# A change to a kernel

A Trainium2 kernel in Tile. Each change is traced through the code before it is run; then its result is given, and at the end why.

## The inputs

From the reference program:

~~~python
kernel_name = 'mk_gnn_preln_d1_gnn_r8_3109e3'
_drawn_inputs = setup_inputs
def setup_inputs(seed: int=0):
    np.random.seed(seed)
    _w = jnp.asarray
    def _rec_inputs():
        import jax
        import jax.numpy as jnp
        _gk = jax.random.key(seed)
        x = -0.0003713 + 1 * jax.random.normal(jax.random.fold_in(_gk, 1), (6250, 256), jnp.float32)
        _s = jax.random.randint(jax.random.fold_in(_gk, 2), (100000,), 0, 6250, jnp.int32)
        _d = jax.random.randint(jax.random.fold_in(_gk, 3), (100000,), 0, 6250, jnp.int32)
        _loop = jnp.arange(6250, dtype=jnp.int32)
        src = jnp.concatenate([_s, _d, _loop])
        dst = jnp.concatenate([_d, _s, _loop])
        _o = jnp.argsort(dst, stable=True)
        src = src[_o]
        dst = dst[_o]
        edge_attr_65 = 0.000166551 + 1.00014 * jax.random.normal(jax.random.fold_in(_gk, 11), (206250, 65), jnp.float32)
        return (x, src, dst, edge_attr_65)
    x, src, dst, edge_attr_65 = _rec_inputs()
    def _L0_gnn_setup():
        import jax, jax.numpy as jnp
        import numpy as np
        N_NODES = 6250
        N_EDGES = 100000
        D = 256
        F_EDGE = 64
        LN_EPS = 1e-05
        key = jax.random.key(seed)
        ks = jax.random.split(key, 12)
        s = 0.05
        return {'x': jax.random.normal(ks[0], (N_NODES, D), jnp.float32), 'edge_index': jax.random.randint(ks[1], (2, N_EDGES), 0, N_NODES, jnp.int64), 'edge_attr': jax.random.normal(ks[2], (N_EDGES, F_EDGE + 1), jnp.float32), 'W_e1': jax.random.normal(ks[3], (D, F_EDGE), jnp.float32) * s, 'b_e1': jnp.zeros((D,), jnp.float32), 'W_e2': jax.random.normal(ks[4], (D, D), jnp.float32) * s, 'b_e2': jnp.zeros((D,), jnp.float32), 'W_le': jax.random.normal(ks[5], (D, D), jnp.float32) * s, 'b_le': jnp.zeros((D,), jnp.float32), 'W_g1': jax.random.normal(ks[6], (D, D), jnp.float32) * s, 'b_g1': jnp.zeros((D,), jnp.float32), 'ln_g': jnp.ones((D,), jnp.float32), 'ln_b': jnp.zeros((D,), jnp.float32), 'W_g2': jax.random.normal(ks[7], (D, D), jnp.float32) * s, 'b_g2': jnp.zeros((D,), jnp.float32)}
    _L0_gnn_all = _L0_gnn_setup()
    _L0_gnn_in = {k: v for k, v in _L0_gnn_all.items() if k in ('W_e1', 'b_e1', 'W_e2', 'b_e2', 'W_le', 'b_le', 'W_g1', 'b_g1', 'ln_g', 'ln_b', 'W_g2', 'b_g2')}
    del _L0_gnn_all
    return {'x': x, 'src': src, 'dst': dst, 'edge_attr_65': edge_attr_65, 'L0_gnn_W_e1': _L0_gnn_in['W_e1'], 'L0_gnn_b_e1': _L0_gnn_in['b_e1'], 'L0_gnn_W_e2': _L0_gnn_in['W_e2'], 'L0_gnn_b_e2': _L0_gnn_in['b_e2'], 'L0_gnn_W_le': _L0_gnn_in['W_le'], 'L0_gnn_b_le': _L0_gnn_in['b_le'], 'L0_gnn_W_g1': _L0_gnn_in['W_g1'], 'L0_gnn_b_g1': _L0_gnn_in['b_g1'], 'L0_gnn_ln_g': _L0_gnn_in['ln_g'], 'L0_gnn_ln_b': _L0_gnn_in['ln_b'], 'L0_gnn_W_g2': _L0_gnn_in['W_g2'], 'L0_gnn_b_g2': _L0_gnn_in['b_g2']}
def setup_inputs(seed=0):
    import zlib
    import numpy as np
    out = dict(_drawn_inputs(seed))
    spreads = {'L0_gnn_b_e1': (0.0, 2.0),
     'L0_gnn_b_e2': (0.0, 0.445),
     'L0_gnn_b_le': (0.0, 0.1),
     'L0_gnn_b_g1': (0.0, 2.0),
     'L0_gnn_ln_g': (1.0, 0.2),
     'L0_gnn_ln_b': (0.0, 0.1),
     'L0_gnn_b_g2': (0.0, 0.1)}
    factors = {'edge_attr_65': 4.079, 'L0_gnn_W_e1': 4.893}
    for name, (base, spread) in spreads.items():
        noise = np.random.default_rng([zlib.crc32(name.encode()), seed]).standard_normal(out[name].shape)
        drawn = base * np.exp(spread * noise) if base else spread * noise
        out[name] = jnp.asarray(drawn.astype(out[name].dtype))
    for name, factor in factors.items():
        out[name] = (out[name] * factor).astype(out[name].dtype)
    return out
~~~

## The kernel

This version passes the check below. Parts that the changes do not touch are left out, as marked.

~~~python
from collections import deque
from contextlib import ExitStack
import concourse.bass as bass
import concourse.tile as tile
from concourse import mybir
from concourse.masks import make_identity, make_lower_triangular
from concourse._compat import with_exitstack
F32 = mybir.dt.float32
I32 = mybir.dt.int32
AF = mybir.ActivationFunctionType
ALU = mybir.AluOpType
AX = mybir.AxisListType
PSUM = bass.MemoryType.PSUM
DRAM = bass.MemoryType.DRAM
P = 128
N = 6250
D = 256
F = 64
E = 206250
EPS = 1e-5
NW = -(-N // P)
S = 4
L = 6
W = 32
GE = S * L * P
NF = E // GE
NB = NF * L + 1
NT = NB * S
NG = NF + 1
NP = -(-NB // 2)
FAR = NG - 2
# ... lines 32 to 46 stand in the diff
CH = 4
AHEAD = 10
CLEAR = 4
assert NP % 2 == 0 and DEG * N == E and NF * GE + S * P >= E
def group_of(b):
    return b // L
def blocks_of(g):
    return range(g * L, min((g + 1) * L, NB))
def windows_of(g):
    lo = (GE * g - MARGIN) // DEG
    hi = (GE * (g + 1) + MARGIN) // DEG
    return [w for w in range(NW) if w * P <= hi and (w + 1) * P > lo]
def groups_of(w):
    return [g for g in range(NG) if w in windows_of(g)]
def chunks():
    t = 0
    while t < NW:
# ... lines 64 to 75 left out
def gnn_kernel(ctx: ExitStack, tc: tile.TileContext, x, src_c, dst_c, dst_r, pol_c, raw_t, w_e1t, w_e2,
               w_let, w_g1t, w_g2t, vec_c, row_v, x_t, out):
    nc = tc.nc
    const = ctx.enter_context(tc.tile_pool(name="const", bufs=1))
    dram = ctx.enter_context(tc.tile_pool(name="dram", bufs=1, space=DRAM))
    hb_d = dram.tile([N, D], F32, name="hb_d")
# ... lines 82 to 93 left out
    we1_s = const.tile([P, D], F32, name="we1_s")
    wc_s = const.tile([P, 2, D], F32, name="wc_s")
    bc_s = const.tile([P, 2, D], F32, name="bc_s")
    src_s = const.tile([P, NT], I32, name="src_s")
    pol_s = const.tile([P, NT], F32, name="pol_s")
# ... lines 99 to 108 left out
    def behind(ins, other):
        if other is not None:
            tc.add_manual_dep(ins.ins, other.ins.name, mybir.DependencyInfo(
                mybir.DependencyClass.Sync, mybir.DependencyReason.DATA), reason="one wait for several")
    def apart_from(ins, *others):
        for other in others:
            if other is not None:
                tc.declare_no_dep(ins.ins, other.ins, reason="what is waited for has waited for it")
# ... lines 117 to 127 left out
    def finish_nodes(nd, ps, w, n):
# ... lines 129 to 171 left out
        def third(nT, xt):
            nT, a = nT
            po = ps()
            for c in range(2):
                z = nc.tensor.matmul(po[:n, 0, :], nT[:, c, :n], wg2_s[:, c, :], start=c == 0, stop=c == 1)
                if c == 0:
                    behind(z, a)
            ps.wrote(z)
            ot = nd.tile([P, D], F32, name="ot")
            ps.read(nc.vector.tensor_add(ot[:n], po[:n, 0, :], xt[:n]))
            for i, (a, b) in enumerate(spread_out(n)):
                eng = nc.scalar if i else nc.sync
                eng.dma_start(out=out[bass.ds(r + a, b - a), :], in_=ot[a:b])
        def load_x():
            xt = nd.tile([P, D], F32, name="xt3")
            for a, b in spread_out(n):
                nc.sync.dma_start(out=xt[a:b], in_=x[bass.ds(r + a, b - a), :])
            return xt
        def offset(xt):
            nc.vector.scalar_tensor_tensor(xt[:n], xt[:n], zero_c[:n], bg2_b[:n], op0=ALU.add, op1=ALU.add)
        return turn, first, second, third, load_x, offset
    NU = 2 * NB
    fast = ExitStack()
    fast.enter_context(tc.manual_schedule())
# ... lines 196 to 204 stand in the diff
        raw, fours, sel, e1, hg, msg, ms = {}, {}, {}, {}, {}, {}, {}
        pd = psd.tile([P, 2, D], F32, name="pd")
# ... lines 207 to 229 stand in the diff
            t, k = divmod(q, 2)
            if k == 0:
                fours[t] = ld.tile([P, 2, 512], F32, name="raw")
            raw[q] = fours[t][:, k, :]
            if q < 4:
                nc.sync.dma_start(out=raw[q], in_=raw_t[t, :, k, :])
            elif k == 0:
                nc.sync.dma_start(out=fours[t], in_=raw_t[t])
        def first_layer(q):
            bs = [b for b in (2 * q, 2 * q + 1) if b < NB]
            if not bs:
# ... lines 241 to 301 stand in the diff
            if not by_two(q):
                if q + 2 < NP:
                    first_layer(q + 2)
                sums(q == NP - 1)
                if q % 2 == 0:
                    load_pair(q + 4)
                    load_pair(q + 5)
            elif q % 2 == 0:
                sums(False)
                first_layer(q + 2)
# ... lines 312 to 319 stand in the diff
        nc.vector.memset(zero_c, 0.0)
        nc.vector.memset(ones, 1.0)
        nc.vector.memset(rs_s, 0.0)
        nc.vector.memset(nm_s, 0.0)
        for _ in range(9):
            nc.tensor.matmul(ps()[:, 0, :P], ones, ones, start=True, stop=True)
        make_identity(nc, ident)
        warm = const.tile([P, 1], F32, name="warm")
        nc.scalar.activation(warm, eps_t, AF.Sqrt, bias=eps_t)
        nc.scalar.dma_start(out=we1_s, in_=w_e1t)
        vecs = load("vecs", [P, 8], vec_c, nc.scalar)
        be1_s, be2_s, lng_s, lnb_s = (vecs[:, 2 * i:2 * i + 2] for i in range(4))
        src_0 = const.tile([P, 2 * RAW], I32, name="src_0")
        mv_0 = const.tile([P, 2 * RAW, 2], F32, name="mv_0")
        rs_0 = const.tile([P, 2 * RAW], F32, name="rs_0")
        nm_0 = const.tile([P, 2 * RAW], F32, name="nm_0")
        nc.scalar.dma_start(out=src_0, in_=src_c[:, :2 * RAW])
        load_pair(0)
        early = ExitStack()
# ... lines 339 to 350 left out
        for u in range(RAW):
            hg[u] = places[u]
            for i in range(2):
                nc.gpsimd.indirect_dma_start(
                    out=hg[u][:, i, :], out_offset=None, in_=x,
                    in_offset=bass.IndirectOffsetOnAxis(ap=src_0[:, 2 * u + i:2 * u + i + 1], axis=0))
# ... lines 357 to 359 left out
        with tc.tile_pool(name="p1", bufs=4) as p1, tc.tile_pool(name="p1x", bufs=11) as p1x:
# ... lines 361 to 366 left out
                    xts[k] = p1x.tile([P, CH, D], F32, name="xt")
# ... lines 368 to 380 left out
            def nodes_out(k):
# ... lines 382 to 385 left out
                xt = xts.pop(k)
# ... lines 387 to 394 left out
            def product():
# ... lines 396 to 404 left out
            def offset():
                pw = ps()
                for i in range(2):
                    for j in range(2):
                        nc.tensor.matmul(pw[:, i, :], be2_b[:, j, :], wle_s[:, j, :], start=j == 0, stop=j == 1)
                nc.scalar.activation(bc_s, pw, AF.Copy)
# ... lines 411 to 426 left out
            for k in range(len(parts) + 1):
                last = len(parts) - 1
# ... lines 429 to 507 left out
        def by_group(i, op):
            def step():
                nc.vector.tensor_reduce(far[:, i, :NF], dst_f[:, :full].rearrange("p (g r) -> p g r", r=L * S),
                                        axis=AX.X, op=op)
                nc.vector.tensor_reduce(far[:, i, NF:], dst_f[:, full:], axis=AX.X, op=op)
            return step
        def by_row(i, op):
            def step():
# ... lines 516 to 522 left out
        def verdict():
            nc.vector.scalar_tensor_tensor(far[:, 0, :], far[:, 0, :], float(DEG), mid, op0=ALU.mult, op1=ALU.subtract)
            nc.vector.scalar_tensor_tensor(far[:, 1, :], far[:, 1, :], -float(DEG), mid, op0=ALU.mult, op1=ALU.add)
            nc.vector.tensor_reduce(ends[:, 2:3], far.rearrange("p a b -> p (a b)"), axis=AX.X, op=ALU.max)
            nc.vector.tensor_scalar(bad[:, 0:1], ends[:, 0:1], float(W - 1), None, op0=ALU.is_gt)
            nc.vector.tensor_scalar(bad[:, 1:2], ends[:, 1:2], 0.0, None, op0=ALU.is_lt)
            nc.vector.tensor_scalar(bad[:, 2:3], ends[:, 2:3], float(GE // 2 + MARGIN), None, op0=ALU.is_gt)
            nc.vector.tensor_scalar(bad[:, 3:4], ends[:, 3:4], float(W), None, op0=ALU.is_lt)
        def count():
            pq = ps()
            nc.tensor.matmul(pq[:4, 0, 0:1], bad, ones[:, 0:1], start=True, stop=True)
            nc.vector.tensor_copy(bad4, pq[:4, 0, 0:1])
        def total():
            pq = ps()
            nc.tensor.matmul(pq[:1, 0, 0:1], bad4, ones[0:4, 0:1], start=True, stop=True)
            nc.vector.tensor_copy(bad_i, pq[:1, 0, 0:1])
        with tc.tile_pool(name="hg", bufs=1) as hg_p, tc.tile_pool(name="ms", bufs=4) as ms_p, \
                tc.tile_pool(name="sel2", bufs=6) as sel2_p, tc.tile_pool(name="ab", bufs=2) as ab_p, \
                tc.tile_pool(name="nh", bufs=2) as nh, tc.tile_pool(name="nd", bufs=3) as nd, \
# ... lines 542 to 583 stand in the diff
                    op1=ALU.is_equal)
            def piece():
                due_now = [s for s in steps if s[0] <= now][:1]
                if due_now:
                    steps.remove(due_now[0])
# ... lines 589 to 621 stand in the diff
                                         start=k == 0, stop=b == blocks_of(g)[-1])
# ... lines 623 to 631 stand in the diff
                    ms[g] = ms_p.tile([P, D], F32, name="ms")
                    if g != NG - 2:
                        nc.scalar.activation(ms[g], acc.pop(g), AF.Copy)
                    else:
                        nc.vector.tensor_copy(ms[g], acc.pop(g))
                    sel.pop(g)
                    if g < FAR:
                        soon(1, lambda: rows_out(g, 0))
                        soon(2, lambda: rows_out(g, 1))
# ... lines 641 to 648 stand in the diff
                            late[w] = node_work(w)
            def add_pairs(last=False):
                nonlocal summed
                whole_groups = []
# ... lines 653 to 666 stand in the diff
            todo = {}
            now = 0
# ... lines 669 to 674 stand in the diff
            def soon(n, fn):
                moves.setdefault(now + n, []).append(fn)
            def clear(w):
                if groups_of(w)[-1] < FAR:
                    wide = "(q r) i d -> q (r i d)"
                    nc.sync.dma_start(out=sum_d[w * P:(w + 1) * P].rearrange(wide, q=16),
                                      in_=zero_d.rearrange(wide, q=16))
            def rows_out(g, k):
                if k == 0:
                    _, firsts[g] = nc.values_load_multi_w_load_instructions(
                        base_i[0:1, g * S:(g + 1) * S], engines=[mybir.EngineType.SP], min_val=0, max_val=N,
                        skip_runtime_bounds_check_because="a row of a node")
                for i in range(2):
                    j = 2 * k + i
                    nc.sync.dma_start(out=sum_d[bass.ds(firsts[g][j], W), i, :], in_=ms[g][j * W:(j + 1) * W, :])
            def far_work(w):
                box = {}
                turn, first, second, third, load_x, offset = finish_nodes(nd, ps, w, P)
                def h_of_x():
                    box["xt"] = load_x()
                    box["h"] = nh.tile([P, 2, P], F32, name="stb").rearrange("p a b -> p (a b)")
                def load():
                    nc.scalar.activation(box["h"], box["xt"], AF.Relu, bias=nm_s[:, w:w + 1], scale=rs_s[:, w:w + 1])
                    box["ab"] = ab_p.tile([P, 2, D], F32, name="ab")
                    nc.sync.dma_start(out=box["ab"], in_=sum_d[w * P:(w + 1) * P])
                def add(i):
                    nc.vector.tensor_add(box["h"], box["h"], box["ab"][:, i, :])
                def turned():
                    box["hT"] = turn(box["h"], nh, "hT")
                    at(now + 3, one)
                def one():
                    box["hs"] = first(box["hT"])
                    at(now + 5, two)
                def two():
                    box["nT"] = second(box["hs"])
                    at(now + 4, lambda: third(box["nT"], box["xt"]))
                soon(1, h_of_x)
                soon(4, load)
                steps.extend((now + 6, lambda i=i: add(i)) for i in range(2))
                steps.append((now + 7, lambda: offset(box["xt"])))
                at(now + 9, turned)
            def at(u, fn):
                todo.setdefault(max(u, now), deque()).append(fn)
            def node_work(w, spread_now=False):
                n = min(P, N - w * P)
                gs = groups_of(w)
                box = {}
                far_apart = (3, 5, 4) if gs[-1] < NG - 3 else (2, 3, 2)
                turn, first, second, third, load_x, offset = finish_nodes(nd, ps, w, n)
                def spread():
                    box["xt"] = load_x()
                    box["hT"] = nh.tile([P, 2, P], F32, name="hT")
                    nc.sync.dma_start(out=box["hT"][:, :, :n], in_=x_t[:, :, w * P:w * P + n])
                    st = nh.tile([P, 2, P], F32, name="stb")
                    nc.sync.dma_start(out=st, in_=st_d[w:w + 1].to_broadcast([P, 2, P]))
                    box["st"] = st
                    box["sel2"] = []
                    for g in gs:
                        s2 = sel2_p.tile([P, P], F32, name="s2")
                        nc.vector.tensor_scalar(s2, iota_p, rowid[:, g:g + 1], float(-w * P), op0=ALU.subtract,
                                                op1=ALU.is_equal)
                        box["sel2"].append(s2)
                    steps.extend((now + 3, lambda i=i, c=c: ready(i, c)) for i in range(2) for c in range(2))
                    steps.append((now + 3, lambda: offset(box["xt"])))
                def ready(i, c):
                    hT, st = box["hT"], box["st"]
                    nc.vector.scalar_tensor_tensor(hT[:, c, :n], hT[:, c, :n], zero_c, st[:, i, :n], op0=ALU.add,
                                                   op1=(ALU.mult, ALU.add)[i])
                def sums_of(part):
                    for c in range(2):
                        if part[0] == gs[0]:
                            box["pa", c] = ps()[:, 0, :n]
                        for g in part:
                            nc.tensor.matmul(box["pa", c], ms[g][:, c * P:(c + 1) * P],
                                             box["sel2"][gs.index(g)][:, :n], start=g == gs[0], stop=g == gs[-1])
                def halves_out():
                    hT = box["hT"]
                    for c in range(2):
                        nc.vector.scalar_tensor_tensor(hT[:, c, :n], hT[:, c, :n], 0.0, box["pa", c], op0=ALU.max,
                                                       op1=ALU.add)
                def rows_of():
                    hT = box["hT"]
                    pa = ps()
                    for c in range(2):
                        for i, g in enumerate(gs):
                            nc.tensor.matmul(pa[:, c, :n], ms[g][:, c * P:(c + 1) * P], box["sel2"][i][:, :n],
                                             start=i == 0, stop=i == len(gs) - 1)
                    nc.vector.scalar_tensor_tensor(hT[:, :, :n], hT[:, :, :n], 0.0, pa[:, :, :n], op0=ALU.max,
                                                   op1=ALU.add)
                    if gs[-1] < NG - 2:
                        at(now + far_apart[0], one)
                def one():
                    box["hs"] = first(box["hT"], gs[-1] >= NG - 2)
                    if gs[-1] < NG - 2:
                        at(now + far_apart[1], two)
                def two():
                    box["nT"] = second(box["hs"])
                    if gs[-1] < NG - 2:
                        at(now + far_apart[2], three)
                def three():
                    third(box["nT"], box["xt"])
                if spread_now:
                    spread()
                else:
                    at(now + 2, spread)
                if gs[-1] < NG - 2:
                    return lambda: at(now + 2, rows_of)
# ... lines 782 to 801 stand in the diff
            now = LEAD
            for w in range(NW):
                if groups_of(w)[0] < CLEAR:
                    soon(8, lambda w=w: clear(w))
            for i, fn in enumerate((by_group(0, ALU.max), by_group(1, ALU.min), by_row(0, ALU.max), by_row(1, ALU.min),
                                    strips_apart, verdict, count, total)):
                at(LEAD + 22 + 5 * i, fn)
# ... lines 809 to 827 stand in the diff
                if len(rest) > 3:
                    piece()
                if u == NU - 24:
                    for w in range(NW):
                        if groups_of(w)[-1] == NG - 1:
                            late[w] = node_work(w, True)
                if u == LEAD + 60:
                    flag = nc.values_load(bad_i[0:1, 0:1], min_val=0, max_val=4 * P)
            while todo:
                now = min(todo)
                for fn in todo.pop(now):
                    fn()
            assert not moves
            while steps:
                steps.popleft()[1]()
            before, last = ending[-2], ending[-1]
            for sums_of, halves_out, rows_of, one, two, three, gs in before:
# ... lines 845 to 853 stand in the diff
            for sums_of, halves_out, rows_of, one, two, three, gs in last:
                sums_of(gs[-1:])
                halves_out()
            for sums_of, halves_out, rows_of, one, two, three, gs in before:
                two()
            for sums_of, halves_out, rows_of, one, two, three, gs in last:
                one()
            for sums_of, halves_out, rows_of, one, two, three, gs in before:
                three()
            for sums_of, halves_out, rows_of, one, two, three, gs in last:
                two()
                three()
        early.close()
        big.close()
    with tc.If(flag > 0):
        any_order(tc, dram, locals())
def any_order(tc, dram, v):
    nc = tc.nc
    acc_d = dram.tile([N + P, D], F32, name="acc_d")
    hb_d, we1_s, wc_s, bc_s, be1_s, ident = (v[k] for k in ("hb_d", "we1_s", "wc_s", "bc_s", "be1_s", "ident"))
# ... lines 874 to 876 left out
    with tc.tile_pool(name="sc", bufs=1) as sc, tc.tile_pool(name="sk", bufs=2) as sk, \
            tc.tile_pool(name="sp1", bufs=1, space=PSUM) as sp1, tc.tile_pool(name="sp2", bufs=2, space=PSUM) as sp2:
        tri = sc.tile([P, P], F32, name="tri")
        make_lower_triangular(nc, tri, 1.0, diag=True)
        spare = sc.tile([P, 1], F32, name="spare")
        nc.gpsimd.iota(spare, pattern=[[0, 1]], base=N, channel_multiplier=1, allow_small_or_imprecise_dtypes=True)
# ... lines 883 to 886 left out
        def start(w, n):
            xt = sk.tile([P, D], F32, name="x_a")
# ... lines 889 to 898 left out
        def pair(t, k):
# ... lines 900 to 918 left out
            e1 = sk.tile([P, 2, 2, 512], F32, name="e1_a")
# ... lines 920 to 925 left out
            for t in range(T):
                s, k = divmod(t, S)
                hg = sk.tile([P, D], F32, name="hg_a")
                nc.gpsimd.indirect_dma_start(out=hg, out_offset=None, in_=hb_d,
                                             in_offset=bass.IndirectOffsetOnAxis(ap=src[:, t:t + 1], axis=0))
# ... lines 931 to 938 left out
                pz = sp2.tile([P, D], F32, name="pz_a")
# ... lines 940 to 945 left out
                pd = sp2.tile([P, D], F32, name="pd_a")
# ... lines 947 to 954 left out
        class Fresh:
            def __call__(self):
                return sp1.tile([P, 1, D], F32, name="ps_a")
            def read(self, ins):
                pass
            wrote = read
        def nodes(w, n):
            ac = sk.tile([P, D], F32, name="ac_a")
            nc.sync.dma_start(out=ac[:n], in_=acc_d[bass.ds(w * P, n), :])
            turn, one, two, three, load_x, offset = v["finish_nodes"](sk, Fresh(), w, n)
            xt = load_x()
# ... lines 966 to 970 left out
def kernel(x, src, dst, edge_attr_65, L0_gnn_W_e1, L0_gnn_b_e1, L0_gnn_W_e2, L0_gnn_b_e2, L0_gnn_W_le, L0_gnn_b_le,
# ... lines 972 to 982 left out
    def tiles(a, fill):
# ... lines 984 to 996 left out
    ins = {
        "x": laid(x),
        "src_c": edge_cols(src, 0),
        "dst_c": edge_cols(dst, N),
        "dst_r": padded(tiles(dst, N), NP * 2 * S, N).reshape(NP, 2 * S * P),
        "pol_c": edge_cols(attr[:, 0], 0),
# ... lines 1003 to 1014 left out
    args = [nc.dram_tensor(k, a.shape, mybir.dt.from_np(a.dtype), kind="ExternalInput").ap()
            for k, a in arrays.items()]
    args.append(nc.dram_tensor("out_0_dram", (N, D), F32, kind="ExternalOutput").ap())
# ... lines 1018 to 1021 left out
~~~

## The check

Each version is built for the chip and then run in the instruction-level simulator with its race detector on. The run must end, and the outputs must be finite and agree with the reference within bounds. A version can fail by a data race, a semaphore race, a deadlock, NaN or inf, wrong values, a read of memory that it has not written, or a refusal by the build. The simulator fills memory that was never written with NaN and refuses most reads of bytes that still belong to an earlier tile. Tile gives a tile its slot at its first write; tiles of one tag take their slots in the order in which the code first writes them, while other ready work may be reordered; a deadlock over slots is found when the kernel is built. The race detector takes semaphore waits and drains, with what follows from them, as order. Queue order serves between TensorE's matmuls and transposes, except in the row-tile case below; on another engine it does not order a compute instruction's write after an earlier compute instruction's read, whatever the distance. It also counts as data races, when nothing orders them, two engines on one PSUM bank and 32-partition quadrant, reads included; two matmuls from different row tiles of one tiling mode into one bank and quadrant; and two Pool instructions in which different Q7 cores both read or both write the same 16 partitions, the cores being counted from each operand's start partition. A wait on an engine's compute instruction covers its earlier compute instructions. Most reads of SBUF or PSUM bytes last written under another tensor's name are refused, padding included.

## Change 1, to the kernel above

~~~diff
--- before.py
+++ after.py
@@ -32,15 +32,12 @@
 MARGIN = 768
 DEG = E // N
 LEAD = 22
-LEAST = 1
-EDGE, LAYER, SUMS, NODES = 1.754, 0.9, 0.46, 0.81
-STEP = 1.288
-AFLOAT = 6.0
-HALF = 4 * EDGE + 2 * LAYER + 2 * SUMS + NODES
 BANKS = 7
-SHRINK = 44
 RAW = 4
 HG = 16 + RAW
+KEPT = 2 * L * 2
+EVERY = 24
+SEEDS = 2
 FEW = 6
 QUIET = (0, 1)
 TURN = 1
@@ -196,9 +193,9 @@
     with fast:
         big = ExitStack()
         ld = big.enter_context(tc.tile_pool(name="ld", bufs=2))
-        sel_p = big.enter_context(tc.tile_pool(name="sel", bufs=3))
+        sel_p = big.enter_context(tc.tile_pool(name="sel", bufs=1))
         e1_p = big.enter_context(tc.tile_pool(name="e1", bufs=1))
-        msg_p = big.enter_context(tc.tile_pool(name="msg", bufs=LEAD + 2))
+        msg_p = big.enter_context(tc.tile_pool(name="msg", bufs=1))
         hx_p = big.enter_context(tc.tile_pool(name="hx", bufs=1))
         psz = big.enter_context(tc.tile_pool(name="psz", bufs=1, space=PSUM))
         psd = big.enter_context(tc.tile_pool(name="psd", bufs=1, space=PSUM))
@@ -207,23 +204,38 @@
         features = [e1_p.tile([P, 2, 512], F32, name=f"e1{i}") for i in range(8)]
         evictions = {}
         places = [hx_p.tile([P, 2, D], F32, name=f"hx{i}") for i in range(RAW)]
-        users = {}
-        banks = [psz.tile([P, 2, D], F32, name=f"pz{i}") for i in range(BANKS)]
-        class Ring:
-            taken = 0
-            readers = {}
-            writers = {}
+        kept = [msg_p.tile([P, 2, D], F32, name=f"msg{i}") for i in range(KEPT)]
+        select_in = [sel_p.tile([P, L * S, W], F32, name=f"sel{i}") for i in range(3)]
+        users, formerly = {}, {}
+        class Bank:
+            def __init__(self, tile):
+                self.tile, self.held, self.whole, self.last = tile, False, False, 0
+                self.reader = self.writer = None
+        class Banks:
+            def __init__(self):
+                self.all = [Bank(psz.tile([P, 2, D], F32, name=f"pz{i}")) for i in range(BANKS)]
+                self.uses = 0
+            def take(self, whole, of=None):
+                free = [b for b in self.all if not b.held and (of is None or b.whole == of)]
+                if not free:
+                    return None
+                bank = min(free, key=lambda b: b.last)
+                self.touch(bank)
+                bank.whole = whole
+                return bank
+            def touch(self, bank):
+                self.uses += 1
+                bank.last = self.uses
             def __call__(self):
-                self.taken += 1
-                return banks[self.taken % BANKS]
-            def read(self, ins, back=0):
-                self.readers[self.taken - back] = ins
-            def wrote(self, ins, back=0):
-                self.writers[self.taken - back] = ins
-            def old(self):
-                n = self.taken - BANKS
-                return self.readers.get(n), self.writers.get(n)
-        ps = Ring()
+                self.now = self.take(False, False) or self.take(False)
+                self.now.reader = self.now.writer = None
+                return self.now.tile
+            def read(self, ins):
+                self.now.reader = ins
+                self.touch(self.now)
+            def wrote(self, ins):
+                self.now.writer = ins
+        ps = Banks()
         def load_pair(q):
             if q >= NP:
                 return
@@ -241,61 +253,74 @@
                 return
             for b in bs:
                 e1[b] = features[b % 8]
-            pe, z, readers = {}, {}, {}
+            bank, z, olds = {}, {}, {}
             for c in range(2):
-                olds = []
+                for s in range(len(bs)):
+                    bank[s, c] = k = ps.take(True)
+                    k.held = True
+                    olds[s, c] = k.reader
+                    k.before = k.writer if k.reader is not None else None
                 for s, b in enumerate(bs):
-                    pe[s, c] = ps().rearrange("p a b -> p (a b)")
-                    olds.append(ps.old())
-                for s, b in enumerate(bs):
-                    z[c] = nc.tensor.matmul(pe[s, c], we1_s[s * F:(s + 1) * F, c * P:(c + 1) * P],
+                    z[c] = nc.tensor.matmul(bank[s, c].tile.rearrange("p a b -> p (a b)"),
+                                            we1_s[s * F:(s + 1) * F, c * P:(c + 1) * P],
                                             raw[q][s * F:(s + 1) * F, :], start=True, stop=True)
-                    ps.wrote(z[c], len(bs) - 1 - s)
-                    reader, writer = olds[s]
-                    readers[s, c] = reader
-                    if reader is not None and writer is not None:
-                        tc.declare_no_dep(z[c].ins, writer.ins, reason="the bank's reader has waited for it")
+                    apart_from(z[c], bank[s, c].before)
+                    bank[s, c].writer = z[c]
                     if s == 0:
-                        for reader, _ in olds[1:]:
-                            behind(z[c], reader)
-                paced(LAYER, z[c], c == 0 and not (by_two(q - 2) and q % 2))
+                        for other in range(1, len(bs)):
+                            behind(z[c], olds[other, c])
             for c in range(2):
                 for s, b in enumerate(bs):
-                    if s == c == 1:
-                        a = nc.vector.tensor_scalar(e1[b][:, c, :], pe[s, c], be1_s[:, c:c + 1], 0.0, op0=ALU.add,
+                    pe = bank[s, c].tile.rearrange("p a b -> p (a b)")
+                    if s == 1 and (c == 1 or q > FEW):
+                        a = nc.vector.tensor_scalar(e1[b][:, c, :], pe, be1_s[:, c:c + 1], 0.0, op0=ALU.add,
                                                     op1=ALU.max)
                     else:
-                        a = nc.scalar.activation(e1[b][:, c, :], pe[s, c], AF.Relu, bias=be1_s[:, c:c + 1])
+                        a = nc.scalar.activation(e1[b][:, c, :], pe, AF.Relu, bias=be1_s[:, c:c + 1])
                     behind(a, z[c])
                     evictions[b, c] = a
-                    apart_from(a, evictions.get((b - 8, c)), readers[s, c])
-                    ps.read(a, len(bs) * (1 - c) + len(bs) - 1 - s)
+                    apart_from(a, evictions.get((b - 8, c)), olds[s, c])
+                    bank[s, c].reader = a
+                    bank[s, c].held = False
+                    ps.touch(bank[s, c])
             raw.pop(q)
         def plain(u):
             return u < LEAD and u % 3 == 1
-        def edge_part(u):
-            nonlocal last_z
+        def products_of(u, bank, seeded):
             b, v = divmod(u, 2)
-            pz = ps()
-            before, _ = ps.old()
             for i in range(2):
                 k = (2 * v + i) * P
                 for c in range(2):
-                    last_z = nc.tensor.matmul(pz[:, i, :], e1[b][:, c, k:k + P], wc_s[:, c, :], start=c == 0, stop=c == 1)
-            ps.wrote(last_z)
-            msg[u] = msg_p.tile([P, 2, D], F32, name="msg")
-            if plain(u):
-                a = nc.scalar.activation(msg[u], pz, AF.Copy)
-            else:
-                a = nc.vector.tensor_add(msg[u], pz, bc_s)
-            ps.read(a)
-            apart_from(a, before)
+                    z = nc.tensor.matmul(bank.tile[:, i, :], e1[b][:, c, k:k + P], wc_s[:, c, :],
+                                         start=not seeded and i == c == 0, stop=c == 1, skip_group_check=True)
+            bank.writer = z
             if v == 1:
                 e1.pop(b)
-            paced(EDGE, last_z, by_two(u // 4) and u % 8 == 5)
-        last_z = None
+        def edge_part(u):
+            if u in seeds:
+                products_of(u, seeds[u], True)
+                return
+            bank = ps.take(True)
+            before = bank.reader
+            products_of(u, bank, False)
+            msg[u] = kept[u]
+            if plain(u):
+                a = nc.scalar.activation(msg[u], bank.tile, AF.Copy)
+            else:
+                a = nc.vector.tensor_add(msg[u], bank.tile, bc_s)
+            apart_from(a, before)
+            bank.reader = a
+            ps.touch(bank)
+        seeds = {}
+        def seed(u):
+            if KEPT <= u < NU and u not in seeds:
+                bank = ps.take(True, True)
+                bank.held = True
+                a = nc.scalar.activation(bank.tile, bc_s, AF.Copy)
+                if bank.reader is not None:
+                    apart_from(a, bank.writer)
+                seeds[u] = bank
         sums = lambda last: None
-        paced = lambda us, behind, gate=False: None
         def by_two(q):
             return FEW <= q < NP - FEW
         def turn_of(q):
@@ -312,8 +337,9 @@
                 first_layer(q + 3)
                 load_pair(q + 4)
                 load_pair(q + 5)
-        def forward(u):
+        def forward(u, between=lambda: None):
             edge_part(u)
+            between()
             if u % 4 == TURN:
                 turn_of(u // 4)
         nc.vector.memset(eps_t, EPS)
@@ -542,42 +568,35 @@
                 tc.tile_pool(name="nk", bufs=1) as nk:
             base_i = nk.tile([1, NG * S], I32, name="base_i")
             zrow = nk.tile([P, D], F32, name="zrow")
-            places.extend(hg_p.tile([P, 2, D], F32, name=f"hg{i}") for i in range(RAW, HG))
-            got = 2 * RAW
+            free = deque((hg_p.tile([P, 2, D], F32, name=f"hg{i}"), ()) for i in range(RAW, HG))
+            fetched = RAW
+            order = list(range(KEPT, NU))
+            beside = {}
+            for r in range(RAW, KEPT):
+                i = KEPT + EVERY * (r - RAW + 1)
+                beside[i] = r
+                order.insert(order.index(i), r)
+            order = deque(order)
             acc = {}
             done = {}
-            made = 0
-            summed = 0
-            spent = 0.0
-            def gather(behind=None):
-                nonlocal got
-                u, i = divmod(got, 2)
-                got += 1
-                if i == 0:
-                    hg[u] = places[u % HG]
-                g = nc.gpsimd.indirect_dma_start(
-                    out=hg[u][:, i, :], out_offset=None, in_=hb_d,
-                    in_offset=bass.IndirectOffsetOnAxis(ap=src_s[:, 2 * u + i:2 * u + i + 1], axis=0))
-                apart_from(g, *users.get(u - HG, ()))
-                if behind is not None:
-                    tc.add_manual_dep(g.ins, behind.ins.name, mybir.DependencyInfo(
-                        mybir.DependencyClass.Sync, mybir.DependencyReason.DATA), reason="gathers in step with PE")
-            def gathers(last):
-                while got < 2 * min(NU, last):
-                    gather()
-            def in_step(us, behind, gate=False):
-                nonlocal spent
-                spent += us
-                while gate and (got - 2 * RAW) * STEP < spent + AFLOAT + HALF and got < 2 * min(NU, 4 * summed + HG):
-                    gather(behind)
-                    behind = None
+            made = KEPT
+            summed = KEPT // 4
+            def gathers():
+                while free and order:
+                    u = order.popleft()
+                    hg[u], formerly[u] = free.popleft()
+                    for i in range(2):
+                        g = nc.gpsimd.indirect_dma_start(
+                            out=hg[u][:, i, :], out_offset=None, in_=hb_d,
+                            in_offset=bass.IndirectOffsetOnAxis(ap=src_s[:, 2 * u + i:2 * u + i + 1], axis=0))
+                        apart_from(g, *formerly[u])
             def select(g):
                 return [(g, lambda k=k: rows_of_blocks(g, k)) for k in range(0, len(blocks_of(g)), 2)]
             def rows_of_blocks(g, k):
                 t = (g * L + k) * S
                 n = min(2, len(blocks_of(g)) - k) * S
                 if k == 0:
-                    sel[g] = sel_p.tile([P, L * S, W], F32, name="sel")
+                    sel[g] = select_in[g % 2 if g >= KEPT // (2 * L) else 2]
                 nc.vector.scalar_tensor_tensor(
                     sel[g][:, k * S:k * S + n, :], iota_w.rearrange("p (o w) -> p o w", o=1).to_broadcast([P, n, W]),
                     zero_c, rel[:, t:t + n].rearrange("p (t o) -> p t o", o=1).to_broadcast([P, n, W]), op0=ALU.add,
@@ -589,33 +608,49 @@
                     due_now[0][1]()
                 elif rest:
                     rest.popleft()[1]()
-            def whole(u, between=lambda: None):
-                m = msg.pop(u)
+            def whole(u):
+                bank = seeds.pop(u)
+                for i in range(2):
+                    product = nc.vector.scalar_tensor_tensor(
+                        hg[u][:, i, :], bank.tile[:, i, :], pol_s[:, 2 * u + i:2 * u + i + 1], hg[u][:, i, :],
+                        op0=ALU.mult, op1=ALU.add)
+                    apart_from(product, *formerly[u])
+                    users.setdefault(u, []).append(product)
+                    if u == NU - 1:
+                        nc.scalar.activation(hg[u][:, i, :], hg[u][:, i, :], AF.Relu)
+                bank.reader = product
+                bank.held = False
+                ps.touch(bank)
+                if u < NU - 1:
+                    done[u] = product, nc.scalar.activation(hg[u], hg[u], AF.Relu)
+                    apart_from(done[u][1], *formerly[u])
+                    users[u].append(done[u][1])
+            def whole_kept(u):
+                m = msg[u]
                 if u < RAW:
                     nc.vector.tensor_add(hg[u], hg[u], ble_b.rearrange("p (o d) -> p o d", o=1).to_broadcast([P, 2, D]))
                 if plain(u):
                     nc.vector.tensor_add(m, m, bc_s)
                 for i in range(2):
-                    if i:
-                        between()
-                    product = nc.vector.scalar_tensor_tensor(hg[u][:, i, :], m[:, i, :], pol_s[:, 2 * u + i:2 * u + i + 1],
+                    nc.vector.scalar_tensor_tensor(m[:, i, :], m[:, i, :], pol_s[:, 2 * u + i:2 * u + i + 1],
                                                    hg[u][:, i, :], op0=ALU.mult, op1=ALU.add)
-                    apart_from(product, *users.get(u - HG, ()))
-                    users.setdefault(u, []).append(product)
-                    if u == NU - 1:
-                        nc.scalar.activation(hg[u][:, i, :], hg[u][:, i, :], AF.Relu)
-                if u < NU - 1:
-                    done[u] = product, nc.scalar.activation(hg[u], hg[u], AF.Relu)
-                    apart_from(done[u][1], *users.get(u - HG, ()))
-                    users[u].append(done[u][1])
+                nc.scalar.activation(m, m, AF.Relu)
+                free.append((hg[u], ()))
+                hg[u] = m
+                u += 1
+                if u % (2 * L) == 0:
+                    g = u // (2 * L) - 1
+                    rest.extend(select(g))
+                    ready.append(g)
             def add_up(b, newest=()):
-                nonlocal spent
                 g = group_of(b)
                 k = b - g * L
+                early = g < KEPT // (2 * L)
                 if k == 0:
-                    acc[g] = pd[:, g % 2, :] if g < NG - 1 else ps()[:, 0, :]
-                    while rest and rest[0][0] <= g:
-                        rest.popleft()[1]()
+                    acc[g] = ps()[:, 0, :] if early or g == NG - 1 else pd[:, g % 2, :]
+                    for s in [s for s in rest if s[0] == g or early and s[0] < KEPT // (2 * L)]:
+                        rest.remove(s)
+                        s[1]()
                 for j in range(S):
                     m = hg[2 * b + j // 2]
                     z = nc.tensor.matmul(acc[g][j * W:(j + 1) * W, :], sel[g][:, k * S + j, :], m[:, j % 2, :],
@@ -623,9 +658,12 @@
                     if j == 0:
                         for other in newest:
                             behind(z, other)
-                hg.pop(2 * b)
-                hg.pop(2 * b + 1)
-                spent += SUMS
+                for u in (2 * b, 2 * b + 1):
+                    if early:
+                        hg.pop(u)
+                    else:
+                        free.append((hg.pop(u), users.pop(u, ())))
+                        formerly.pop(u, None)
                 return g if b == blocks_of(g)[-1] else None
             def keep(g):
                 if g is not None:
@@ -641,8 +679,10 @@
                     for w in range(NW):
                         if groups_of(w)[0] == g + CLEAR:
                             soon(6, lambda w=w: clear(w))
-                        if groups_of(w)[-1] == g < FAR:
-                            far_work(w)
+                        if w in left and g in left[w]:
+                            left[w].remove(g)
+                            if not left[w]:
+                                far_work(w)
                         elif groups_of(w)[-1] == g:
                             late.pop(w)()
                         elif groups_of(w)[-1] == g + 1 == FAR:
@@ -653,14 +693,20 @@
                 pairs = 0
                 while summed + pairs < NP and min(4 * (summed + pairs) + 4, NU) < made + last:
                     pairs += 1
+                for g in ready:
+                    for b in blocks_of(g):
+                        whole_groups.append(add_up(b))
+                    keep(g)
+                    whole_groups.pop()
+                ready.clear()
                 for _ in range(pairs):
                     newest = done.get(4 * summed + 3, ())
                     for b in (2 * summed, 2 * summed + 1):
                         if b < NB:
                             whole_groups.append(add_up(b, newest))
                             newest = ()
-                            if b % L == 0 and group_of(b) + 2 < NG:
-                                rest.extend(select(group_of(b) + 2))
+                            if b % L == 0 and group_of(b) + 1 < NG:
+                                rest.extend(select(group_of(b) + 1))
                     summed += 1
                 for g in whole_groups:
                     keep(g)
@@ -669,6 +715,8 @@
             late = {}
             steps = deque()
             rest = deque()
+            ready = []
+            left = {w: set(groups_of(w)) for w in range(NW) if groups_of(w)[-1] < FAR}
             ending = {-2: [], -1: []}
             moves = {}
             firsts = {}
@@ -782,20 +830,16 @@
                 ending[gs[-1] - NG].append((sums_of, halves_out, rows_of, one, two, three, gs))
                 return lambda: None
             def due():
-                nonlocal spent
                 fns = todo.pop(now, deque())
                 if fns and not (by_two(now // 4) and now % 8 in QUIET):
-                    spent += NODES
                     fns.popleft()()
                 if fns:
                     todo.setdefault(now + 1, deque()).extendleft(reversed(fns))
-            gathers(RAW + 1)
+            gathers()
             sums = add_pairs
-            paced = in_step
-            in_step(0.0, None, True)
             def strips():
                 rows_of_edges()
-                rest.extend(select(0) + select(1))
+                rest.extend(select(KEPT // (2 * L)))
             for i, fn in ((0, first_rows), (1, strips), (5, row_numbers), (6, stats_out),
                           (8, node_weights)):
                 at(LEAD + i, fn)
@@ -809,19 +853,18 @@
             flag = None
             for u in range(LEAD, NU):
                 now = u
-                forward(u)
-                if u >= NU - 24:
-                    gathers(4 * summed + HG)
-                lag = max(LEAST, LEAD - RAW - u // SHRINK) + (by_two(u // 4) and (u + 1) % 8 == TURN)
-                ready_for = min(u + 1 - lag, 5 * (u + 1 - LEAD) // 4)
-                between = piece
-                while made < ready_for:
-                    gathers(made + 1)
-                    whole(made, between)
-                    made += 1
-                    between = lambda: None
-                if between is piece:
+                def between():
+                    nonlocal made
+                    seed(u + SEEDS)
                     piece()
+                    if KEPT <= u < NU - 1:
+                        whole(u)
+                        made += 1
+                    r = u - LEAD if u < LEAD + RAW else beside.get(u - 1)
+                    if r is not None:
+                        whole_kept(r)
+                forward(u, between)
+                gathers()
                 due()
                 for fn in moves.pop(now, []):
                     fn()
@@ -845,9 +888,8 @@
                 rows_of()
             for sums_of, halves_out, rows_of, one, two, three, gs in last:
                 sums_of(gs[:-1])
-            while made < NU:
-                whole(made)
-                made += 1
+            whole(NU - 1)
+            made = NU
             for sums_of, halves_out, rows_of, one, two, three, gs in before:
                 one()
             add_pairs(last=True)
~~~

### Trace

1. Hunks in order.
- Constants: `KEPT` = 24, `EVERY` = 24, `SEEDS` = 2; the pacing constants go.
- Pools: `sel` and `msg` go to bufs=1, with 3 `sel{i}` and 24 `msg{i}` tiles.
- `Ring` becomes `Banks`: 7 PSUM banks, each with `held`, `whole`, `last`, `reader`, `writer`.
- `first_layer` holds up to four banks. `edge_part` writes `kept[u]` or accumulates on a seeded bank.
- `seed` has ScalarE write `bc_s` into a bank.
- Gathers run from a `free` list and an `order` list. `whole` handles units from 24 on, `whole_kept` units 0..23.
- `add_up` uses a `ps()` bank for early groups. `keep` starts `far_work` from `left`.
- `add_pairs` drains `ready` first. The main loop runs `between`; the tail runs `whole(NU - 1)`.

2. Numbers: GE = 4*6*128 = 3072, NF = 67, NB = 403, NT = 1612, NG = 68, NP = 202, NU = 806, FAR = 66, DEG = 33. A group is 12 units, so groups 0 and 1 are exactly the 24 kept units. Space: 24 `msg` tiles and 3 `sel` tiles are as many as before.

3. Are the written-bits right for a seed? `take(True, True)` takes only a bank with `whole` set. Such a bank was last written by a 512-column `start=True` matmul, or by `products_of`. There `start=not seeded and i == c == 0` clears the bank once; the half i=1 finds its bits clear, overwrites and sets them. All 512 columns then have the bit. The Trainium skill's PSUM page says a ScalarE write leaves the bits alone and that a matmul without the flag adds where the bit is set. So bc_s plus the products results. A small `ps()` use sets `whole` False, which keeps such a bank from being seeded.

4. Can the banks run out? At step u, `seed(u + SEEDS)` makes three held (u, u+1, u+2), then `whole(u)` releases one. `first_layer` runs in `turn_of`, after `between`, so 2 + 4 = 6 are held, and all four are released at its end. `ps()` always finds one. A seed needs a free bank marked whole: `first_layer` marks four at a time, and `ps()` prefers non-whole banks, so repeated small uses recycle the same ones. No shortage shows in the printed lines.

5. Are dropped dependences covered? The seed drops its order after `bank.writer`, but still waits for `bank.reader`, which read that writer's result. An eviction drops `olds[s, c]`; its z waited for them, either itself or through `behind(z[c], olds[other, c])`, and TensorE issues in order. In `whole`, both drops of `formerly[u]` rest on the gather. That gather drops the old DVE and ACT users of the tile, whose readers were the matmuls of `add_up`; the gather still waits for those matmuls, and the first of them of a pair was put behind `done`. Closed by `behind(z, other)` for that pair.

6. Do gathers keep pace? 16 `hg` tiles take units 24..39 at first; `whole_kept(0..3)` at u = 22..25 frees four `hx` tiles for 40..43. The first regular sum with pairs is at u = 33 (made = 34), which frees units 24..31. Later, a sum at u = 8k+1 frees through 8k-1, and 20 tiles reach 8k+19, or 8k+18 with one kept unit inside; the next sum is at 8k+9. `hg[u]` therefore exists at each `whole(u)`.

7. When do the kept groups finish? `i = KEPT + EVERY * (r - RAW + 1)` gives r=4 → 48, r=11 → 216, r=23 → 504. `whole_kept` runs at u = i+1, so group 0 becomes ready at u = 217 and group 1 at u = 505. Groups 2, 3, 4, ... are summed from u = 33 on. `keep` is thus called as 2, 3, ..., about 17, 0, ..., 1.

8. Does anything in `keep` rely on ascending groups? `far_work` is corrected by `left`. The clearing line just above it is unchanged: `if groups_of(w)[0] == g + CLEAR:` then `soon(6, lambda w=w: clear(w))`. With g = 0 or 1 it clears windows whose first group is 4 or 5. The initial loop covers only `groups_of(w)[0] < CLEAR`, that is first groups 0..3.

9. Which windows are those? `windows_of` by hand:
- g=3: lo 256, hi 395 → w 2, 3.
- g=4: lo 349, hi 488 → w 2, 3.
- g=5: lo 442, hi 581 → w 3, 4.
- g=6: lo 535, hi 674 → w 4, 5.
- g=7: lo 628, hi 768 → w 4, 5, 6.
- g=8: lo 721 → w 4 is out.

No window starts with group 4. Window 4 (rows 512..639) starts with group 5, so its clear is tied to `keep(1)`, after u = 505. `left[4]` = {5, 6, 7}, so `far_work(4)` starts when group 7 is kept, soon after unit 95.

10. Does `far_work(4)` read bytes nobody wrote? It loads `sum_d[w * P:(w + 1) * P]`, both parity planes, into `ab`. `rows_out` writes W = 32 rows per strip, into plane i = j % 2. A strip holds L*128 = 768 edges, about 23 rows, so strips on one plane start about 46 rows apart and leave about 14 rows unwritten between them. In 128 rows each plane has such gaps. The clear with `zero_d` was what filled them. Lines 82 to 93 are left out, so the allocation of `sum_d` is unseen; the per-window clears show that its zeros come from `clear`.

11. What follows? Unwritten DRAM is NaN in the simulator. The load into `ab` reads these rows, and `add(i)` would then add them to h: `nc.vector.tensor_add(box["h"], box["h"], box["ab"][:, i, :])`. The later clear at u above 505 only wipes rows already consumed; it cannot help. Tile orders conflicting accesses in the order written, so this happens on every schedule.

12. Remaining places, briefly. `select_in[2]` serves groups 0 and 1, rewritten long after group 0's matmuls, under ordinary tracking. `select_in[(g + 1) % 2]` is rewritten for g+1 from the start of g on, when g-1's matmuls are already written. An early `acc` in a `ps()` bank is read by `keep` before another `ps()` call, as `add_up` and `keep` are adjacent. `ms` has 4 slots, and its rows leave at soon(1) and soon(2).

13. Forecast: the certain fault is window 4, read before its clear. It would show as NaN in rows 512..639. Naming it a read of unwritten memory is the nearest alternative, but unwritten DRAM is NaN in the simulator, so NaN should appear first.

Verdict before the run: it produces NaN or inf (chance of passing: 5 in 100).

### Result

The version deadlocked.

~~~text
DeadlockException: Deadlock detected!
Tile xt3_11823 (needed by I-11824, InstDMACopy from kernel.py::185) is waiting for a slot of tag 'xt3' (without tag= or offset=, a tile's tag is its name) of pool 'nd' (bufs=3); all of that tag's slots are held by xt3_11592, xt3_11806, xt3_11809.
If the tiles on a line above must be live at the same time, raise bufs= for their tag or give some of them another tag.
  line 1060, in kernel: with tile.TileContext(nc) as tc:
~~~

## Trying a fix

Every `xt3` slot of `nd` (bufs=3) is held when `load_x` wants a fourth. At u = 505 `whole_kept(23)` readies group 1, so `add_pairs` runs `keep(1)`, then `keep(41)`, as group 41 ends at unit 503. Window 0 has groups 0, 1; window 1 has 1, 2; window 29 ends with 41. The `left` branch starts all three `far_work`s; window 28, started at 497, keeps its tile to about 519. Identifiers probably mean windows 28, 0, 1, waiting 29. `ab` and `nh` have two slots, and `turned` expects its adds done, so windows 0 and 1 need free intervals. Starts are 521, 545 and 569, 593: 529 and 577 fit. Window 4's clear stays late (steps 8 to 11). Group 65 now closes at 793, putting window 47's `hT` before window 46's is consumed.

~~~diff
--- before.py
+++ after.py
@@ -678,9 +678,11 @@
                         soon(2, lambda: rows_out(g, 1))
                     for w in range(NW):
-                        if groups_of(w)[0] == g + CLEAR:
+                        if g >= KEPT // (2 * L) and groups_of(w)[0] == g + CLEAR:
                             soon(6, lambda w=w: clear(w))
                         if w in left and g in left[w]:
                             left[w].remove(g)
-                            if not left[w]:
+                            if not left[w] and g < KEPT // (2 * L):
+                                soon(24 + 48 * w, lambda w=w: far_work(w))
+                            elif not left[w]:
                                 far_work(w)
                         elif groups_of(w)[-1] == g:
@@ -825,5 +827,5 @@
                     spread()
                 else:
-                    at(now + 2, spread)
+                    at(now + 6, spread)
                 if gs[-1] < NG - 2:
                     return lambda: at(now + 2, rows_of)
@@ -846,5 +848,5 @@
             now = LEAD
             for w in range(NW):
-                if groups_of(w)[0] < CLEAR:
+                if groups_of(w)[0] < CLEAR + KEPT // (2 * L):
                     soon(8, lambda w=w: clear(w))
             for i, fn in enumerate((by_group(0, ALU.max), by_group(1, ALU.min), by_row(0, ALU.max), by_row(1, ALU.min),
~~~

Windows 0 and 1 start at 529 and 577, each eight steps after one regular window and sixteen before the next, a spacing already used by regular windows; `xt3`, `ab` and `nh` then stay within their slots. Window 4 is cleared at the start. Window 47 spreads at 799, as before the change. What remains open is what the deadlock hid: the dropped dependences, two sets of row registers at once, and the left-out tiles of `finish_nodes`. Chance of passing: 66 in 100.

The patched version stopped with an error in the simulator.

~~~text
RuntimeError: I-18358: start=True matmul into pz5_150 clears the has_written bits of its PSUM bank on partitions 0-127 while an accumulation group is still open there (no stop=True yet): that group's next start=False matmul would overwrite its partial sums instead of accumulating
~~~

### A second try, on top of the first

The first try's fault is gone: the build completes and the simulator reaches I-18358. The new fault was hidden behind it. In the tail `sums_of(gs[:-1])` runs for window 48, whose groups are 65, 66, 67; each half starts at 65 and stops only at 67, so both stay open. Their banks come from `ps()`. The old `Ring` gave the next of seven banks per call. The change's `take(False, False) or take(False)` prefers a free bank that is not whole, and nothing marks the halves' banks held. With one such bank, the second half gets the first half's; `one()` of window 47 or group 67's `acc` could also take either. A repair can hold both banks until `halves_out` reads them. The printed `rows_of` and `third` close their sums before another call.

~~~diff
--- before.py
+++ after.py
@@ -795,4 +795,6 @@
                         if part[0] == gs[0]:
                             box["pa", c] = ps()[:, 0, :n]
+                            box["bank", c] = ps.now
+                            ps.now.held = True
                         for g in part:
                             nc.tensor.matmul(box["pa", c], ms[g][:, c * P:(c + 1) * P],
@@ -803,4 +805,6 @@
                         nc.vector.scalar_tensor_tensor(hT[:, c, :n], hT[:, c, :n], 0.0, box["pa", c], op0=ALU.max,
                                                        op1=ALU.add)
+                        box["bank", c].held = False
+                        ps.touch(box["bank", c])
                 def rows_of():
                     hT = box["hT"]
~~~

Held banks are skipped by every `take`, so no start can reach an open half, and the halves get different banks. In the tail only the seed of unit 805 is held besides, until `whole(NU - 1)`, so five of seven banks are free for window 47 and group 67. `reader` stays None on the released banks, which drops no dependence. Left open are races over dropped dependences and any left-out function that keeps two `ps()` banks live. Chance of passing: 75 in 100.

The patched version passed the check.

The run confirms that both reported faults are gone in the simulator; the patched version was not run on a chip. The patch cures both. It gives up the immediate start of windows 0 and 1, by 24 and 72 steps. The clear of window 4 at the start and the move of window 47's `spread` to 799 were not tested alone, so neither is proven needed. The delays rest on hand-counted steps: `soon(24 + 48 * w, ...)` asserts no free slot.

## Why change 1 failed

A tag's tiles live at once may not exceed `bufs`, which is printed as `bufs=3` for `nd`. Before the change, groups were kept in ascending order, so windows started as their groups passed and windows 0, 1 and 29 never started together.

The second rule is the Trainium skill's on PSUM: a start clears the written-bits of the whole bank in the quadrants it writes, so no other start may reach that bank in the quadrants of a sum that is still open. `Ring` protected the two halves by moving to another of seven banks at each call.

On a chip. The build stops while the instructions are being ordered, so no program exists and nothing reaches a chip.

The trace in hindsight. Step 8 made the error that hid the first fault: "`far_work` is corrected by `left`". `left` corrects when a window is complete, but not how many start together. Step 12 checked `ms` and `sel`, yet no step counted `nd`.

Step 7 already had group 1 ready at u = 505; `windows_of` for groups 0 to 2 and 40 to 42 at that point would have shown the crowd. Its "about 17, 0" is more exactly 16, 0, 17: at u = 217 `ready` is drained first, so `keep(0)` precedes `keep(17)`.

Step 4 held the second fault. It noted that "repeated small uses recycle the same ones" and took this as a reason for safety, without asking which sums stay open over a second `ps()` call. Step 12 asked that for an early `acc` only, not for `sums_of`.

The clear fault of steps 8 to 11 follows from the printed lines, if no left-out line writes zeros to `sum_d`, but no run showed it. The build stopped earlier, so step 13's ranking was wrong. The patched version clears window 4 at the start.

To carry over. When a change postpones some work items so that several complete in one step or close together, count every tile their follow-on work holds, with the items already in flight, against that tag's `bufs`. Do this before tracing values. When it also replaces a rotation of banks by a choice among free ones, list every sum that stays open over another call and check that no such call can take its bank, here by marking it held.
